# A change to a kernel

A Trainium2 kernel in raw Bass. Each change is traced through the code before it is run; then its result is given, and at the end why.

## The inputs

From the reference program:

~~~python
kernel_name = 'mk_decoder_preln_d1_seqx_r8_6795c0'
~~~

The reference program's inputs, by name, type and shape:

~~~text
x: float32 [128, 64, 128]
ctx_1024: float32 [128, 64, 128]
mask_BxS2_if1: int32 [128, 64]
L0_attn_Wq: float32 [128, 128]
L0_attn_Wk: float32 [128, 128]
L0_attn_Wv: float32 [128, 128]
L0_attn_Wo: float32 [128, 128]
L0_ffn_ln_scale: float32 [128]
L0_ffn_ln_bias: float32 [128]
L0_ffn_gate_w: float32 [8, 128]
L0_ffn_Wg: float32 [8, 128, 256]
L0_ffn_Wu: float32 [8, 128, 256]
L0_ffn_Wd: float32 [8, 256, 128]
L0_ffn_sWg: float32 [128, 256]
L0_ffn_sWu: float32 [128, 256]
L0_ffn_sWd: float32 [256, 128]
~~~

## The kernel

This version passes the check below. Parts that the changes do not touch are left out, as marked.

~~~python
import numpy as np
import concourse.bass as bass
from concourse import mybir
from contextlib import ExitStack
F32 = mybir.dt.float32
BF16 = mybir.dt.bfloat16
F32R = mybir.dt.float32r
I32 = mybir.dt.int32
ALU = mybir.AluOpType
ACT = mybir.ActivationFunctionType
AX = mybir.AxisListType.X
P = 128
SEQS, T, D = 128, 64, 128
TOKENS = SEQS * T
H, DH = 16, 8
HALF = DH // 2
TILES = TOKENS // P
GT = 4
GROUPS = TILES // GT
# ... lines 20 to 28 left out
SHARED_FROM = GROUPS + 2
BEHIND = 4
RING = 4
E, INTER, TOP = 8, 256, 2
# ... lines 33 to 40 left out
PARTS = (EARLY, GROUPS - EARLY)
PART_TILES = [(TOP * GN * n + E * (P - 1)) // P for n in PARTS]
# ... lines 43 to 45 left out
PART_SPARE = [m - TOP * GT * n for m, n in zip(PART_TILES, PARTS)]
PART_ROWS = [E * r + m * P for r, m in zip(REGIONS, PART_SPARE)]
PART_AT = (0, PART_ROWS[0])
EARLY_SUM, SUM_EVERY = PART_FIRST[1] + UNROLL - 1, 3
ROWS = sum(PART_ROWS)
ROW = D + 2
NOWHERE = 1 << 20
LAG = 6
E_RING = 6
TILE_BITS = 7
C_STEPS = 21
X_FIRST = 4 * GT
# ... lines 58 to 63 stand in the diff
CONST_AT = dict(zip(CONST, np.cumsum([0, *CONST.values()])[:-1].tolist()))
CONST_N = sum(CONST.values())
def shape_constants():
    c = np.zeros((P, CONST_N), np.float32)
# ... lines 68 to 70 left out
    part("ident")[:] = np.eye(P)
    part("late")[:] = np.where((p % T)[:, None] < np.arange(T)[None, :], NEVER, 0.0)
    inv = np.float32(10000.0) ** (-np.arange(HALF, dtype=np.float32) / np.float32(HALF))
    ang = (p % T).astype(np.float32)[:, None] * inv[None, :].astype(np.float32)
    part("cos")[:] = np.cos(ang)
    part("turn")[:] = np.concatenate([-np.sin(ang), np.sin(ang)], axis=1)
    part("row")[:] = (p // DH % RH)[:, None] == np.arange(RH)[None, :]
    part("half")[:] = (p // T)[:, None] == np.arange(C)[None, :]
# ... lines 79 to 81 left out
    n = np.arange(GT * TOP)
    part("place")[:] = p[:, None] + (n // TOP * P + n % TOP * TOKENS)[None, :]
# ... lines 84 to 87 left out
def on(g):
    return not isinstance(g, int) or 0 <= g < GROUPS
def since(g, first):
    return not isinstance(g, int) or g >= first
def decoder_block(nc, x, ctx, mask, wq, wk, wv, wo, ln_scale, ln_bias, gate_w, wg, wu, wd, swg, swu, swd,
                  consts, out):
    routed = nc.dram_tensor("routed", [ROWS, ROW], F32, kind="Internal").ap()
    mixed = nc.dram_tensor("mixed", [TOP * TOKENS, D], F32, kind="Internal").ap()
    with ExitStack() as stack:
        def sb(name, shape, dt=F32):
            room_of[name] = -(-nc.sbuf_base // SB_ALIGN) * SB_ALIGN
            return stack.enter_context(nc.sbuf_tensor(name, shape, dt))
# ... lines 100 to 104 left out
        banks = [pair[:, n * 512:(n + 1) * 512] for pair in (pair_x, pair_y) for n in range(2)]\
            + [stack.enter_context(nc.psum_tensor(f"bank{n}", [P, 512], F32)) for n in range(4, 8)]
        A_O, B_O, FRONT0, FRONT1 = 4, 5, 6, 7
        S_UP, S_O = ((0, 1), (2, 3)), (4, 5)
        F_UP, F_HT, F_X, F_O = (0, 1, 2), (3, 4), 6, (5, 7)
        X = sb("X", [P, TILES, D])
        xfT = sb("xfT", [P, TOKENS])
        con = sb("con", [P, CONST_N])
        wqkvT = sb("wqkvT", [P, 3 * D])
# ... lines 114 to 120 left out
        before = sb("before", [P, P], BF16)
# ... lines 122 to 129 left out
        ident, late, cos, turn, row, halves, order = (
            const(n) for n in ("ident", "late", "cos", "turn", "row", "half", "order"))
# ... lines 132 to 135 left out
        a_xn = sb("a_xn", [P, GT, D])
        a_xnT = sb("a_xnT", [P, GN])
        qk = sb("qk", [P, GT * 2 * D])
        rot = sb("rot", [P, GT * 2 * D])
        phi = sb("phi", [P, GT * 2 * D])
# ... lines 141 to 148 left out
        a_y = sb("a_y", [P, GT, D])
# ... lines 150 to 154 left out
        b_xn = sb("b_xn", [P, GT, D])
        ctxP = sb("ctxP", [P, GT, D])
        ctxD = sb("ctxD", [P, GS, D])
        maskB = sb("maskB", [P, GN], I32)
# ... lines 159 to 164 left out
        ExT = sb("ExT", [P, 2, 2, R // 2, C, T])
        b_rec = sb("b_rec", [P, 2, R * C])
        c_stat = sb("c_stat", [P, GT, 6])
        c_mv = sb("c_mv", [P, GT, 2])
# ... lines 169 to 175 stand in the diff
        c_min = sb("c_min", [P, TOP, GT])
        c_pick = sb("c_pick", [P, TOP, GT, E])
        c_sel = sb("c_sel", [P, GT, E], BF16)
        c_m = sb("c_m", [P, GT])
        c_best = sb("c_best", [P, TOP, GT])
# ... lines 181 to 187 stand in the diff
        tick = sb("tick", [P, 2])
        t_cnt = sb("t_cnt", [1, len(PARTS) * E])
        t_int = sb("t_int", [1, len(PARTS) * E], I32)
        t_nt = sb("t_nt", [1, len(PARTS) * E])
# ... lines 192 to 196 left out
        t_pad = sb("t_pad", [1, len(PARTS) * E], I32)
        t_expert = sb("t_expert", [1, TILE_MAX], I32)
        t_row = sb("t_row", [1, TILE_MAX], I32)
# ... lines 200 to 207 left out
        f_x = in_room_of("ExT", "f_x", [P, UNROLL, ROW], F32)
# ... lines 209 to 216 left out
        f_y = in_room_of("Ex", "f_y", [P, UNROLL, D], F32)
        y_in = Cblk[:].rearrange("p m b i c r q e -> p (m b i c r q e)")
        y_in2 = Kblk[:].rearrange("p m s r n -> p (m s r n)")
        names = """w_in x_in0 x_in1 x_in2 con_in s_in ffw_in set_z set_ps set_cp set_ps2 set_d
            a_st a_ag a_pw a_rsd a_xnd a_xnT_ps a_xnTd a_qk_ps a_qkd a_v_ps a_vd a_r2 a_r1 a_mn a_ex a_ph
            a_qT_ps a_kT_ps a_qb a_s a_am a_av a_dn a_rc a_yd a_yT_ps a_yTd a_o a_x1
# ... lines 223 to 235 stand in the diff
        block = stack.enter_context(nc.Block())
        tok = x.rearrange("(t s) k d -> (s k) t d", s=2)
        tok_out = out.rearrange("(t s) k d -> (s k) t d", s=2)
        ctx_v = ctx.rearrange("b k d -> k b d")
        ctx_p = ctx.rearrange("(t s) k d -> (s k) t d", s=2)
        mixed_v = mixed.rearrange("(o t p) d -> o p t d", o=TOP, p=P)
        def group(i):
            return bass.ds(i * GT, GT)
        def steps(step):
            for s in range(-3, GROUPS + BEHIND + 1):
# ... lines 246 to 250 left out
        def s_is_last(s):
            return isinstance(s, int) and s == GROUPS + BEHIND - 1
# ... lines 253 to 265 left out
        def _(sp):
# ... lines 267 to 274 left out
            def load_ctx(j):
                sp.dma_start(ctxP[:, :, :], ctx_p[:, group(j), :]).then_inc(S["b_in"], 16)
                for half in range(2):
                    sp.dma_start(ctxD[half * T:(half + 1) * T, :, :],
                                 ctx_v[:, bass.ds(j * GS, GS), :]).then_inc(S["b_in"], 16)
                sp.dma_start(maskB[:, :], mask[bass.ds(j * GS, GS), :].rearrange("b k -> (b k)")
                             .rearrange("(o n) -> o n", o=1).to_broadcast([P, GN])).then_inc(S["b_in"], 16)
# ... lines 282 to 288 left out
            for at, r, spare in zip(PART_AT, REGIONS, PART_SPARE):
                sp.dma_start(routed[at + E * r:at + E * r + spare * P, :].rearrange("(n p) f -> p n f", p=P),
                             pad[:, :].rearrange("p (o f) -> p o f", o=1).to_broadcast([P, spare, ROW]))\
                    .then_inc(S["t_spare"], 16)
            with sp.Fori(1, GROUPS) as j:
# ... lines 294 to 299 left out
            sp.wait_ge(S["a_s"], NP * GROUPS)
            sp.wait_ge(S["b_s"], NP * GROUPS)
# ... lines 302 to 306 left out
            def pad_lists(part):
                for e in range(E):
# ... lines 309 to 311 left out
                    sp.dma_start(routed[bass.ds(at, P), :], pad[:, :]).then_inc(S["t_padded"], 16)
            def load_tile(n):
                t, u = divmod(n, UNROLL)
                at = sp.value_load(t_row[0:1, n:n + 1], min_val=0, max_val=ROWS - P)
                if t:
                    sp.wait_ge(f_out[u], 16 * t)
                sp.dma_start(f_x[:, u, :], routed[bass.ds(at, P), :]).then_inc(f_in[u], 16)
# ... lines 319 to 327 left out
                sp.wait_ge(S["y_sum"], i + 1)
                sp.dma_start(tok_out[:, group(i), :], X[:, group(i), :]).then_inc(S["y_st"], 16)
            sp.wait_ge(S["t_ch"], 1)
            pad_lists(0)
# ... lines 332 to 339 stand in the diff
            for n in range(UNROLL, TILE_MAX):
                if n == PART_FIRST[1]:
                    sp.wait_ge(S["t_padded"], 16 * E * len(PARTS))
# ... lines 343 to 355 left out
            for i in range(EARLY, GROUPS):
                load_mixed(i)
            sp.wait_ge(S["y_st"], 16 * GROUPS)
        @block.tensor
        def _(pe):
            pe.wait_ge(S["con_in"], 16)
            pe.wait_ge(S["w_in"], 7 * 16)
            for n in range(4):
                pe.transpose(banks[0][:, n * D:(n + 1) * D], a_xn[:, n, :], ident)
            pe.transpose(banks[1][:, 0:E], b_xn[0:E, 0, :], ident[0:E, 0:E]).then_inc(S["set_ps"], 1)
# ... lines 366 to 369 left out
            def a_norm_T(f, d):
# ... lines 371 to 373 left out
                elif since(f, 1):
                    pe.wait_ge(S["a_ph"], 2 * f)
                for t in range(GT):
                    ins = pe.transpose(banks[FRONT0][:, t * P:(t + 1) * P], a_xn[:, t, :], ident)
                ins.then_inc(S["a_xnT_ps"], 1)
            def a_project(f, h):
                if on(h):
                    pe.wait_ge(S["b_cTd"], h + 1)
                elif f >= 1:
                    pe.wait_ge(S["a_ph"], 2 * f)
                pe.wait_ge(S["a_xnTd"], f + 1)
                for m, bank in enumerate((FRONT1, FRONT0)):
                    for t in range(2):
                        n = 2 * m + t
                        ins = pe.matmul(banks[bank][:, t * 2 * D:(t + 1) * 2 * D], a_xnT[:, n * P:(n + 1) * P],
                                        wqkvT[:, 0:2 * D], start=True, stop=True)
                    ins.then_inc(S["a_qk_ps"], 1)
            def a_project_v(f):
                pe.wait_ge(S["a_qkd"], 2 * f + 1)
# ... lines 393 to 407 left out
            def a_q_T(f, h, c):
                pe.wait_ge(S["a_r1"], f + 1)
                pe.wait_ge(S["a_r2"], 2 * f + 2)
# ... lines 411 to 416 left out
                turned_T(FRONT1, 0).then_inc(S["a_qT_ps"], 1)
            def a_k_T(f, h, d):
                if on(d):
                    pe.wait_ge(S["c_read"], d + 1)
                elif on(h):
                    pe.wait_ge(S["a_yTd"], h + 1)
                turned_T(FRONT0, 1).then_inc(S["a_kT_ps"], 1)
            def a_mask_first(a, j):
# ... lines 425 to 431 left out
                for i in range(2):
                    half = slice(i * T, (i + 1) * T)
# ... lines 434 to 436 left out
            def b_mask_first(b, j, par):
# ... lines 438 to 443 left out
                for i in range(2):
                    half = slice(i * T, (i + 1) * T)
# ... lines 446 to 488 left out
            def a_out_T(h, f, d):
                pe.wait_ge(S["a_yd"], 2 * h + 2)
                if on(f):
                    pe.wait_ge(S["a_qkd"], 2 * f + 2)
# ... lines 493 to 507 left out
            def b_ctx_T(h, a):
# ... lines 509 to 513 left out
                for b in range(GS // 2):
                    ins = pe.transpose(banks[FRONT1][:, b * P:(b + 1) * P], ctxP[:, b, :], ident)
                ins.then_inc(S["b_cT_ps"], 1)
            def b_norm_T(h, f):
# ... lines 518 to 520 left out
                for t in range(GT):
                    ins = pe.transpose(banks[FRONT1][:, t * P:(t + 1) * P], b_xn[:, t, :], ident)
                ins.then_inc(S["b_qT_ps"], 1)
            def b_probs_T(b, j, a, a_j):
# ... lines 525 to 529 left out
                for s in range(2):
                    for rp in range(R // 2):
                        ins = pe.transpose(banks[s][:, rp * P:(rp + 1) * P],
                                           Ex[:, j % 2, rp // 2, s, rp % 2 * 2:rp % 2 * 2 + 2, :]
                                           .rearrange("p r n -> p (r n)"), ident)
                ins.then_inc(S["b_eT_ps"], 1)
            def b_values(b, j, par):
# ... lines 537 to 539 left out
                elif j == 0:
                    pe.wait_ge(S["b_cb"], 4 * b + 4)
                    if since(b, 1):
                        pe.wait_ge(S["b_yd"], 2 * b)
                for n in range(R):
                    i, c, r = n // RH, n // 2 % C, n % 2
                    at = j % 2 * H * E9 + n * 2 * E9
# ... lines 547 to 550 left out
                                        start=True, stop=True)
                ins.then_inc(S["b_av"], 1)
            def c_norm_T(c, h, par):
                pe.wait_ge(S["c_xf"], GT * c + GT)
# ... lines 555 to 561 stand in the diff
                    pe.wait_ge(S["a_ph"], 2 * f + 2)
                elif on(d):
                    pe.wait_ge(S["c_read"], d + 1)
                pe.wait_ge(S["c_xfTd"], c + 1)
# ... lines 566 to 569 left out
            def c_positions(d, h):
# ... lines 571 to 576 left out
                for t in range(GT - 1):
                    later = GT - 1 - t
                    pe.matmul(bank[:, (t + 1) * E:GT * E], ones[:, :],
                              c_sel[:, t:t + 1, :].to_broadcast([P, later, E]), start=False, stop=False,
# ... lines 581 to 584 left out
                ins.then_inc(S["c_ps"], 1)
            def s_up(i):
                if i == 0:
                    pe.wait_ge(S["s_in"], 3 * 16)
                    pe.wait_ge(S["w_lo"], 1)
                    pe.wait_ge(S["a_yd"], 2 * GROUPS)
                    pe.wait_ge(S["b_eTd"], NP * GROUPS)
# ... lines 592 to 601 left out
            def s_down(i):
# ... lines 603 to 605 left out
                else:
                    pe.wait_ge(S["b_yd"], 2 * GROUPS)
                for t in range(GT):
                    for c in range(CH):
                        ins = pe.matmul(banks[S_O[i % 2]][:, t * D:(t + 1) * D], s_h[:, i % 2, c, t * P:(t + 1) * P],
                                        shared_down_w[:, c, :], start=(c == 0), stop=(c == CH - 1))
                ins.then_inc(S["s_dn"], 1)
            def step(s, par):
                f, a, h, b, c, d = s + 1, s, s - 1, s - 2, s - 3, s - BEHIND
                odd = 1 - par
# ... lines 616 to 659 left out
            pe.wait_ge(S["s_ac"], GROUPS)
# ... lines 661 to 663 left out
            def tile_T(t, u):
# ... lines 665 to 668 left out
                pe.transpose(banks[F_X][:, 0:P], f_x[:, u, 0:D], ident).then_inc(S["f_xT_ps"], 1)
# ... lines 670 to 712 left out
        def _(act):
            act.wait_ge(S["set_ps"], 1)
            act.copy(wqkvT[:, :], banks[0][:, 0:3 * D]).then_inc(S["set_cp"], 1)
            act.copy(woT[:, :], banks[0][:, 3 * D:4 * D]).then_inc(S["set_cp"], 1)
            act.wait_ge(S["set_ps2"], 1)
            act.mul(gate_sum[:, :], banks[1][:, E:2 * E], -1.0).then_inc(S["set_cp"], 1)
            def normalise(i, src, rs, nm, dst, s_rs, s_xn):
                act.wait_ge(s_rs, i + 1)
                for t in range(GT):
                    act.activation(dst(t), src(t), ACT.Identity, bias=nm[:, t:t + 1], scale=rs[:, t:t + 1]).then_inc(s_xn, 1)
            def x_tile(i):
                return lambda t: X[:, bass.ds(i * GT + t, 1), :].rearrange("p o d -> p (o d)")
# ... lines 725 to 728 left out
            def a_norm_evac(f):
                act.wait_ge(S["a_xnT_ps"], f + 1)
                act.copy(a_xnT[:, :], banks[FRONT0][:, :]).then_inc(S["a_xnTd"], 1)
            def a_qk_evac(f):
                if since(f, 1):
                    act.wait_ge(S["a_ph"], 2 * f)
                for m, bank in enumerate((FRONT1, FRONT0)):
                    act.wait_ge(S["a_qk_ps"], 2 * f + m + 1)
                    act.copy(qk[:, m * GN:(m + 1) * GN], banks[bank][:, :]).then_inc(S["a_qkd"], 1)
            def a_v_evac(f, par):
# ... lines 739 to 743 left out
                for c in range(C):
                    rows = slice(c * T, (c + 1) * T)
                    act.copy(Vblk[rows, par, :, :, c, 0:DH],
                             banks[FRONT1][rows, :].rearrange("p (b r e) -> p b r e", r=R, e=DH))\
                        .then_inc(S["a_vd"], 1)
            def a_exp(f):
                for m, (bank, s_T) in enumerate(((FRONT1, S["a_qT_ps"]), (FRONT0, S["a_kT_ps"]))):
# ... lines 751 to 755 left out
            def a_out_evac(h):
                act.wait_ge(S["a_yT_ps"], h + 1)
                act.copy(a_yT[:, :], banks[FRONT0][:, :]).then_inc(S["a_yTd"], 1)
            def a_mask(a, j):
                act.wait_ge(S["a_s"], NP * a + j + 1)
                if since(a, 1) or j >= 2:
# ... lines 762 to 764 left out
            def b_context(h, par, i):
                act.wait_ge(S["b_in"], B_LOADS * 16 * (h + 1))
                if since(h, 2):
                    act.wait_ge(S["b_av"], NP * (h - 1))
                src = ctxD[:, :, :].rearrange("p b (i r q e) -> p i q b r e", i=2, q=2, e=DH)
                for q in range(2):
                    act.activation(Cblk[:, par, :, i, :, :, q, 0:DH].rearrange("p b c r e -> p b (c r) e"), src[:, i, q],
                                   ACT.Copy, scale=halves[:, q:q + 1])\
                        .then_inc(S["b_cb"], 1)
            def b_norm(h):
                if since(h, 1):
                    act.wait_ge(S["b_qT_ps"], h)
                normalise(h, x_tile(h), b_rs, b_nm, lambda t: b_xn[:, t, :], S["b_rsd"], S["b_xnd"])
            def b_norm_evac(h, par):
                act.wait_ge(S["b_qT_ps"], h + 1)
                if since(h, 2):
                    act.wait_ge(S["b_s"], NP * (h - 1))
                act.copy(Qt[:, par, :], banks[FRONT1][:, :]).then_inc(S["b_qcd"], 1)
# ... lines 783 to 785 left out
                act.activation(probs, probs, ACT.Exp, scale=SCALE).then_inc(S["b_e"], 1)
            def b_probs_evac(b, j):
                act.wait_ge(S["b_eT_ps"], NP * b + j + 1)
                if since(b, 1) or j >= 2:
# ... lines 790 to 804 stand in the diff
                    act.activation(c_e[:, t, :], c_p[:, t, :], ACT.Exp, scale=-1.0, bias=c_min[:, 0, t:t + 1]).then_inc(S["c_ex"], 1)
            def s_high(i):
                if i >= 2:
                    act.wait_ge(S["s_up"], CH * (i - 1))
                else:
                    act.wait_ge(S["a_ph"], 2 * GROUPS)
                act.wait_ge(S["c_xfTd"], i + 1)
                act.copy(s_x_hi[:, i % 2, :], xfT[:, i * GN:(i + 1) * GN]).then_inc(S["s_xh"], 1)
# ... lines 813 to 818 left out
            def step(s, par):
                e, f, a, h, b, c, d = s + 2, s + 1, s, s - 1, s - 2, s - 3, s - BEHIND
                odd = 1 - par
                for k in range(GS):
# ... lines 823 to 827 left out
                    if k == 5 and on(c):
                        c_norm_evac(c, odd)
# ... lines 830 to 837 left out
                    if k == 3 and on(c):
                        c_norm(c, odd)
                    if k == 5 and on(f):
                        a_exp(f)
                    if k == 7 and on(h):
                        b_norm_evac(h, odd)
# ... lines 844 to 847 left out
                    if k == 7 and on(c):
                        c_second_row(c, odd)
                    if shared_of(s, k) + 1 in range(GROUPS):
                        s_high(shared_of(s, k) + 1)
                    if shared_of(s, k) in range(GROUPS):
# ... lines 853 to 860 left out
            act.wait_ge(S["s_ac"], GROUPS)
            def tile_T_evac(t, u):
# ... lines 863 to 866 left out
                act.copy(f_xT_hi[:, u % 3, :], banks[F_X][:, 0:P]).then_inc(S["f_xTd"], 1)
# ... lines 868 to 870 left out
            def tile_end(t, u):
                act.wait_ge(S["f_dn"], t * UNROLL + u + 1)
                act.activation(f_y[:, u, :], banks[F_O[(t * UNROLL + u) % 2]][:, 0:D], ACT.Copy, scale=f_x[:, u, D:D + 1]).then_inc(S["f_yd"], 1)
# ... lines 874 to 883 left out
        def _(pool):
# ... lines 885 to 895 left out
            rows = row.rearrange("p (s r o) -> p s r o", s=1, o=1).to_broadcast([P, 2, RH, T])
            def rsqrt(i, mv, rs, nm, s_ag, s_pw, s_rs, s_xn):
                pool.wait_ge(s_ag, GT * i + GT)
                if since(i, 1):
                    pool.wait_ge(s_xn, GT * i)
                pool.tensor_tensor(rs[:, :], mv[:, :, 1], epsilon[:, :], ALU.add).then_inc(s_pw, 1)
                pool.tensor_tensor(nm[:, :], mv[:, :, 0], minus_one[:, :], ALU.mult).then_inc(s_pw, 1)
# ... lines 903 to 905 left out
                pool.tensor_tensor(nm[:, :], nm[:, :], rs[:, :], ALU.mult).then_inc(s_rs, 1)
            def c_variance(c):
                pool.wait_ge(S["c_rsd"], c + 1)
                pool.tensor_tensor(c_rs2[:, :], c_mv[:, :, 1], c_rs[:, :], ALU.mult).then_inc(S["c_v1"], 1)
                pool.wait_ge(S["c_v1"], c + 1)
                pool.tensor_tensor(c_rs2[:, :], c_rs2[:, :], c_rs[:, :], ALU.mult).then_inc(S["c_v2"], 1)
# ... lines 912 to 915 left out
            def build(dst, src, j):
                both = src[:, 2 * j * T:2 * (j + 1) * T].rearrange("p (s r n) -> p s r n", s=2, r=1)
                return pool.tensor_tensor(dst[:, j, :, :, :], both.to_broadcast([P, 2, RH, T]), rows, ALU.mult)
            def a_block(g, j, par):
                if j == 0:
                    pool.wait_ge(S["a_ph"], 2 * g + 1)
                if since(g, 1):
                    pool.wait_ge(S["a_s"], NP * (g - 1) + j + 1)
                build(Qblk, qT[:, par, :], j).then_inc(S["a_qb"], 1)
            def b_block(g, j, par):
                if j == 0:
                    pool.wait_ge(S["b_cTd"], g + 1)
                if since(g, 1):
                    pool.wait_ge(S["b_s"], NP * (g - 1) + j + 1)
                build(Kblk, ctxT[:, par, :], j).then_inc(S["b_kb"], 1)
# ... lines 931 to 959 stand in the diff
                pool.wait_ge(S["a_vd"], C * GROUPS)
                pool.tensor_copy(shared_up_hi[:, :, :], shared_up_w[:, :, :]).then_inc(S["w_hi"], 1)
                pool.wait_ge(S["w_hi"], 1)
                pool.tensor_tensor(shared_up_lo[:, :, :], shared_up_w[:, :, :], shared_up_hi[:, :, :], ALU.subtract)\
                    .then_inc(S["w_lo"], 1)
            def split_weights(e):
                pool.wait_ge(S["ffw_in"], (2 + CH) * 16)
                pool.wait_ge(S["s_up"], CH * (WUP_N // GN))
                pool.tensor_copy(wup_hi[:, e, :, :], wup[:, e]).then_inc(S["w_hi"], 1)
                pool.wait_ge(S["w_hi"], e + 2)
                pool.tensor_tensor(wup_lo[:, e, :, :], wup[:, e], wup_hi[:, e, :, :], ALU.subtract).then_inc(S["w_lo"], 1)
# ... lines 971 to 988 stand in the diff
                    if k == 3 and on(e) and not s_before(s, -1):
# ... lines 990 to 1004 stand in the diff
                        for n in range(max(3 * (k - 2), 0), min(3 * (k - 1), E)):
                            split_weights(n)
            pool.wait_ge(S["set_z"], SET_ZERO - 1)
            rsqrt(0, a_mv, a_rs, a_nm, S["a_ag"], S["a_pw"], S["a_rsd"], S["a_xnd"])
            pool.wait_ge(S["con_in"], 16)
            for m in range(2):
                for c in range(C):
                    mark = halves[:, c:c + 1].rearrange("p (a o) -> p a o", o=1)
                    pool.tensor_copy(Vblk[:, m, :, :, c, DH], mark.to_broadcast([P, GS, R]))
                    for q in range(2):
                        mark = halves[:, q:q + 1].rearrange("p (a o) -> p a o", o=1)
                        ins = pool.tensor_copy(Cblk[:, m, :, :, c, :, q, DH],
                                               mark.rearrange("p (b i) r -> p b i r", i=1).to_broadcast([P, GS, 2, RH // 2]))
            ins.then_inc(S["set_z"], 1)
            steps(step)
            def tile_scatter(t, u):
                pool.wait_ge(S["f_yd"], t * UNROLL + u + 1)
                pool.indirect_dma_start(mixed[:, :],
                                        bass.IndirectOffsetOnAxis(ap=f_x[:, u, D + 1:D + 2].bitcast(I32), axis=0),
                                        f_y[:, u, :], None, bounds_check=TOP * TOKENS - 1, oob_is_err=False)\
# ... lines 1025 to 1031 left out
        def _(dve):
            def statistics(i, src, stat, mv, s_st, s_ag, s_rs):
                for t in range(GT):
                    dve.bn_stats(stat[:, t, :], src(t)).then_inc(s_st, 1)
                dve.wait_ge(s_st, GT * i + GT)
                if since(i, 1):
# ... lines 1038 to 1040 left out
            def x_tile(i):
                return lambda t: X[:, bass.ds(i * GT + t, 1), :].rearrange("p o d -> p (o d)")
            def a_statistics(f):
                dve.wait_ge(S["x_in2" if since(f, X_FIRST // GT) else "x_in1" if f else "x_in0"], 16)
                statistics(f, x_tile(f), a_stat, a_mv, S["a_st"], S["a_ag"], S["a_rsd"])
            def a_rotate(f):
                dve.wait_ge(S["a_qkd"], 2 * f + 2)
                n = GT * 2 * H * 2
                dve.tensor_tensor(rot[:, :].rearrange("p (n f) -> p n f", f=HALF),
                                  qk[:, :].rearrange("p (n f) -> p n f", f=HALF),
                                  cos.rearrange("p (o f) -> p o f", o=1).to_broadcast([P, n, HALF]), ALU.mult)\
                    .then_inc(S["a_r1"], 1)
            def a_feature(f, par):
                dve.wait_ge(S["a_ex"], f + 1)
                if since(f, 2):
                    dve.wait_ge(S["a_qb"], NP * (f - 1))
                    dve.wait_ge(S["a_s"], NP * (f - 1))
                for m, (bank, dst) in enumerate(((FRONT1, qT[:, par, :]), (FRONT0, Kt[:, par, :]))):
                    dve.scalar_tensor_tensor(dst, banks[bank][:, :], 0.0, qk[:, m * GN:(m + 1) * GN], ALU.max, ALU.add)\
                        .then_inc(S["a_ph"], 1)
            def a_divide(g, m):
# ... lines 1062 to 1069 left out
                dve.tensor_tensor(a_y[:, 2 * m:2 * m + 2, :].rearrange("p t (n e) -> p t n e", e=DH), num[:, :, :, 0:DH],
                                  a_rec[:, :, :].rearrange("p t (n o) -> p t n o", o=1).to_broadcast([P, 2, H, DH]),
                                  ALU.mult).then_inc(S["a_yd"], 1)
# ... lines 1073 to 1097 left out
            def b_divide(g, m):
# ... lines 1099 to 1103 left out
                dve.tensor_tensor(quotient, quotient,
                                  b_rec[:, :, :].rearrange("p t (n o) -> p t n o", o=1).to_broadcast([P, 2, H, DH]),
                                  ALU.mult).then_inc(S["b_qt"], 1)
                dve.wait_ge(S["b_qt"], 2 * g + m + 1)
                xs = X[:, bass.ds(g * GT + 2 * m, 2), :].rearrange("p t (n e) -> p t n e", e=DH)
# ... lines 1109 to 1111 left out
            def c_statistics(c):
                statistics(c, x_tile(c), c_stat, c_mv, S["c_st"], S["c_ag"], S["c_rsd"])
            def per_token(v):
                return v.rearrange("p (t o) -> p t o", o=1).to_broadcast([P, GT, E])
            def per_expert(v):
                return v.rearrange("p (o e) -> p o e", o=1).to_broadcast([P, GT, E])
            def c_chain(c):
                def chain(ins, n):
                    ins.then_inc(S["c_ch"], 1)
                    dve.wait_ge(S["c_ch"], C_STEPS * c + n)
                return chain
            hit = c_hit[:, 0, :, :]
            def c_softmax(c):
                chain = c_chain(c)
# ... lines 1126 to 1128 left out
                chain(dve.tensor_tensor(c_p[:, :, :], logits, per_token(c_rs2[:, :]), ALU.mult), 1)
                chain(dve.tensor_tensor(c_p[:, :, :], per_expert(gate_sum[:, :]), c_p[:, :, :], ALU.subtract), 2)
                chain(dve.tensor_reduce(c_min[:, 0, :], c_p[:, :, :], AX, ALU.min), 3)
            def c_pick_of(src, n, chain, at):
                chain(dve.tensor_tensor(hit, src, per_token(c_min[:, n, :]), ALU.is_equal), at)
                chain(dve.tensor_tensor(hit, hit, per_expert(order), ALU.mult), at + 1)
                chain(dve.tensor_reduce(c_m[:, :], hit, AX, ALU.max), at + 2)
                chain(dve.tensor_tensor(c_pick[:, n, :, :], per_expert(order), per_token(c_m[:, :]), ALU.is_equal), at + 3)
            def c_first(d):
                chain = c_chain(d)
                c_pick_of(c_p[:, :, :], 0, chain, 4)
                chain(dve.scalar_tensor_tensor(c_t[:, :, :], c_pick[:, 0, :, :], TAKEN, c_p[:, :, :], ALU.mult, ALU.add), 8)
            def c_second(d):
                chain = c_chain(d)
                chain(dve.tensor_reduce(c_min[:, 1, :], c_t[:, :, :], AX, ALU.min), 9)
                c_pick_of(c_t[:, :, :], 1, chain, 10)
                dve.tensor_tensor(c_sel[:, :, :], c_pick[:, 0, :, :], c_pick[:, 1, :, :], ALU.add).then_inc(S["c_seld"], 1)
            def c_weights(d, par):
                chain = c_chain(d)
                dve.wait_ge(S["c_ex"], GT * d + GT)
                chain(dve.tensor_reduce(c_m[:, :], c_e[:, :, :], AX, ALU.add), 14)
                chain(dve.tensor_tensor(c_hit[:, :, :, :], c_pick[:, :, :, :],
                                        c_e[:, :, :].rearrange("p (o t) e -> p o t e", o=1).to_broadcast([P, TOP, GT, E]),
                                        ALU.mult), 15)
                chain(dve.tensor_reduce(c_best[:, :, :], c_hit[:, :, :, :], AX, ALU.add), 16)
# ... lines 1154 to 1162 stand in the diff
                dve.wait_ge(S["c_ps"], d + 1)
                bank = banks[FRONT0]
                lists = int(d >= EARLY) * E
                base = c_base[:, lists:lists + E]
                dve.tensor_tensor(c_pos[:, :, :], bank[:, 0:GT * E].rearrange("p (t e) -> p t e", e=E),
                                  per_expert(base), ALU.add).then_inc(S["c_posd"], 1)
                dve.wait_ge(S["c_posd"], d + 1)
                dve.tensor_tensor(base, base, bank[:, GT * E:(GT + 1) * E], ALU.add).then_inc(S["c_read"], 1)
                dve.tensor_tensor(c_hit[:, :, :, :], c_pick[:, :, :, :],
                                  c_pos[:, :, :].rearrange("p (o t) e -> p o t e", o=1).to_broadcast([P, TOP, GT, E]),
                                  ALU.mult).then_inc(S["c_hitd"], 1)
                dve.wait_ge(S["c_hitd"], d + 1)
# ... lines 1175 to 1181 stand in the diff
                ins.then_inc(S["t_ch"], 1)
                dve.wait_ge(S["t_ch"], links[0])
            by_list = [1, len(PARTS), E, E]
            def tiles_per_expert():
                dve.wait_ge(S["c_read"], GROUPS)
# ... lines 1187 to 1192 left out
                link(dve.tensor_tensor(t_sq[:, :, :, :], upto.to_broadcast(by_list),
                                       t_nt[:, :].rearrange("p (n o e) -> p n o e", n=len(PARTS), o=1).to_broadcast(by_list),
                                       ALU.mult))
                link(dve.tensor_reduce(t_end[:, :].rearrange("p (n a) -> p n a", n=len(PARTS)), t_sq[:, :, :, :], AX, ALU.add))
            def tiles(stage):
                for part, (first, count) in enumerate(zip(PART_FIRST, PART_TILES)):
# ... lines 1199 to 1201 left out
                    def by_list_of(v):
                        return v[:, part * E:(part + 1) * E].rearrange("p (o e) -> p o e", o=1).to_broadcast(by_tile)
                    if stage == 0:
                        tile_n = const("tile")[0:1, here].rearrange("p (n o) -> p n o", o=1)
                        link(dve.tensor_tensor(ge, tile_n.to_broadcast(by_tile), by_list_of(t_end), ALU.is_ge))
                        link(dve.tensor_reduce(t_e[:, here], ge, AX, ALU.add))
                    elif stage == 1:
                        link(dve.tensor_tensor(ge, ge, by_list_of(t_nt), ALU.mult))
                        link(dve.tensor_reduce(t_st[:, here], ge, AX, ALU.add))
                    else:
                        link(dve.tensor_tensor(t_st[:, here], const("tile_row")[0:1, here], t_st[:, here], ALU.subtract))
                        link(dve.tensor_scalar(t_st[:, here], t_st[:, here], float(P), None, ALU.mult))
                        link(dve.scalar_tensor_tensor(t_row[:, here], t_e[:, here], float(REGIONS[part]), t_st[:, here],
                                                      ALU.mult, ALU.add))
# ... lines 1216 to 1223 left out
            def s_hidden(i):
                for c in range(CH):
                    dve.wait_ge(S["s_si"], i * CH + c + 1)
                    dve.tensor_tensor(s_h[:, i % 2, c, :], s_sg[:, c, :], banks[S_UP[c][1]][:, :], ALU.mult)\
# ... lines 1228 to 1233 left out
            def step(s, par):
                e, f, a, h, b, c, d = s + 2, s + 1, s, s - 1, s - 2, s - 3, s - BEHIND
                odd = 1 - par
# ... lines 1237 to 1285 left out
            dve.memset(pad[:, D + 1:D + 2].bitcast(I32), NOWHERE).then_inc(S["set_d"], 1)
            dve.wait_ge(S["con_in"], 16)
            dve.tensor_copy(before[:, :], const("before")).then_inc(S["set_d"], 1)
            dve.tensor_copy(never[:, :, :], late.rearrange("p (o n) -> p o n", o=1).to_broadcast([P, C, T]))\
                .then_inc(S["set_d"], 1)
            dve.tensor_tensor(query[:, :], ident[:, 0:T], ident[:, T:2 * T], ALU.add).then_inc(S["set_d"], 1)
# ... lines 1292 to 1295 left out
            dve.tensor_scalar(gateT[:, :], banks[1][:, 0:E], lnp[:, 0:1], None, ALU.mult).then_inc(S["set_d"], 1)
            dve.tensor_scalar(rot[:, P:P + E], banks[1][:, 0:E], lnp[:, 1:2], None, ALU.mult).then_inc(S["set_d"], 1)
# ... lines 1298 to 1306 left out
            def hidden(t, u):
                dve.wait_ge(S["f_si"], t * UNROLL + u + 1)
                dve.tensor_tensor(f_h[:, u % 3, :], f_sg[:, u % 3, :], banks[F_UP[u % 3]][:, INTER:2 * INTER],
                                  ALU.mult).then_inc(S["f_hd"], 1)
# ... lines 1311 to 1355 left out
~~~

## The check

Each version is built for the chip and then run in the instruction-level simulator with its race detector on. The run must end, and the outputs must be finite and agree with the reference within bounds. A version can fail by a data race, a semaphore race, a deadlock, NaN or inf, wrong values, a read of memory that it has not written, or a refusal by the build. The simulator fills memory that was never written with NaN and refuses most reads of bytes that still belong to an earlier tile.

## Change 1, to the kernel above

~~~diff
--- before.py
+++ after.py
@@ -58,6 +58,7 @@
 B_LOADS = 4
 SET_ZERO, SET_DVE = 10, 8
 Y_RING = 4
+C_RING = 3
 SB_ALIGN = 32
 CONST = {"ident": P, "late": T, "cos": HALF, "turn": C * HALF, "row": RH, "half": C, "order": E, "before": P,
          "region": len(PARTS) * E, "place": GT * TOP, "upto": E * E, "tile": TILE_MAX, "tile_row": TILE_MAX}
@@ -169,7 +170,7 @@
         c_rs = sb("c_rs", [P, GT])
         c_nm = sb("c_nm", [P, GT])
         c_rs2 = sb("c_rs2", [P, GT])
-        c_row = sb("c_row", [P, 2, GT, TOP, ROW])
+        c_row = sb("c_row", [P, C_RING, GT, TOP, ROW])
         c_p = sb("c_p", [P, GT, E])
         c_t = sb("c_t", [P, GT, E])
         c_e = sb("c_e", [P, GT, E])
@@ -181,7 +182,7 @@
         c_pos = sb("c_pos", [P, GT, E])
         c_hit = sb("c_hit", [P, TOP, GT, E])
         c_at = sb("c_at", [P, GT, TOP])
-        c_idx = sb("c_idx", [P, 2, GT, TOP], I32)
+        c_idx = sb("c_idx", [P, C_RING, GT, TOP], I32)
         c_place = sb("c_place", [P, GT, TOP])
         c_base = sb("c_base", [P, len(PARTS) * E])
         pad = sb("pad", [P, ROW])
@@ -223,13 +224,13 @@
             b_st b_ag b_pw b_rsd b_xnd b_qT_ps b_qcd b_in b_cT_ps b_cTd b_bi b_kb b_cb b_s b_mx b_sb
             b_e b_eT_ps b_eTd b_av b_rc b_qt b_yd
             c_st c_ag c_pw c_rsd c_xf c_cp c_v1 c_v2 c_ve2 c_rsd2 c_xfT_ps c_xfTd c_lg_ps c_ch c_ex c_seld
-            c_ps c_posd c_hitd c_atd c_read c_idxd c_tick c_sc0 c_sc1
+            c_ps c_posd c_hitd c_atd c_read c_idxd c_tick c_sc0 c_sc1 c_sc2
             t_ch t_done t_spare t_padded
             s_xh s_xl s_up s_si s_hd s_dn s_ac
             f_xT_ps f_xTd f_xTl w_hi w_lo f_up f_si f_hd f_hT_ps f_hTd f_dn f_yd
             y_ad y_sum y_st""".split()
         S = {n: stack.enter_context(nc.semaphore(n)) for n in names}
-        c_sc = [S["c_sc0"], S["c_sc1"]]
+        c_sc = [S["c_sc0"], S["c_sc1"], S["c_sc2"]]
         f_in = [stack.enter_context(nc.semaphore(f"f_in{u}")) for u in range(UNROLL)]
         f_out = [stack.enter_context(nc.semaphore(f"f_out{u}")) for u in range(UNROLL)]
         y_ld = [stack.enter_context(nc.semaphore(f"y_ld{u}")) for u in range(Y_RING)]
@@ -332,8 +333,8 @@
             sp.wait_ge(S["t_done"], 1)
             sp.wait_ge(S["t_padded"], 16 * E)
             sp.wait_ge(S["t_spare"], 16 * len(PARTS))
-            for m in range(2):
-                sp.wait_ge(c_sc[m], 16 * GT * TOP * (GROUPS // 2))
+            for m in range(C_RING):
+                sp.wait_ge(c_sc[m], 16 * GT * TOP * len(range(m, GROUPS, C_RING)))
             for n in range(UNROLL):
                 load_tile(n)
             pad_lists(1)
@@ -555,7 +556,7 @@
                 if on(h):
                     pe.wait_ge(S["a_x1"], h + 1)
                 for t in range(GT):
-                    ins = pe.transpose(banks[FRONT1][:, t * P:(t + 1) * P], c_row[:, par, t, 0, 0:D], ident)
+                    ins = pe.transpose(banks[FRONT1][:, t * P:(t + 1) * P], c_row[:, c % C_RING, t, 0, 0:D], ident)
                 ins.then_inc(S["c_xfT_ps"], 1)
             def c_logits(c, f, d):
                 if on(f):
@@ -790,15 +791,15 @@
                     act.wait_ge(S["b_av"], NP * b + j - 1)
                 act.copy(ExT[:, j % 2].rearrange("p s r c q -> p (s r c q)"), pair_x[:, :]).then_inc(S["b_eTd"], 1)
             def c_norm(c, par):
-                if since(c, 2):
-                    act.wait_ge(c_sc[par], 16 * TOP * GT // 2 * (c - par))
-                normalise(c, x_tile(c), c_rs, c_nm, lambda t: c_row[:, par, t, 0, 0:D], S["c_rsd"], S["c_xf"])
+                if since(c, C_RING):
+                    act.wait_ge(c_sc[c % C_RING], 16 * TOP * GT * (c // C_RING))
+                normalise(c, x_tile(c), c_rs, c_nm, lambda t: c_row[:, c % C_RING, t, 0, 0:D], S["c_rsd"], S["c_xf"])
             def c_norm_evac(c, par):
                 act.wait_ge(S["c_xfT_ps"], c + 1)
                 act.copy(xfT[:, c * GN:(c + 1) * GN], banks[FRONT1][:, :]).then_inc(S["c_xfTd"], 1)
             def c_second_row(c, par):
                 act.wait_ge(S["c_xf"], GT * c + GT)
-                act.copy(c_row[:, par, :, 1, 0:D], c_row[:, par, :, 0, 0:D]).then_inc(S["c_cp"], 1)
+                act.copy(c_row[:, c % C_RING, :, 1, 0:D], c_row[:, c % C_RING, :, 0, 0:D]).then_inc(S["c_cp"], 1)
             def c_exp(c):
                 act.wait_ge(S["c_ch"], C_STEPS * c + 3)
                 for t in range(GT):
@@ -931,29 +932,28 @@
             def b_bias(h, par):
                 pool.tensor_scalar(bias[:, par, :], maskB[:, :], 0.0, MASKED, ALU.is_equal, ALU.mult)\
                     .then_inc(S["b_bi"], 1)
-            def a_rope(f):
-                pool.wait_ge(S["a_qkd"], 2 * f + 2)
-                if since(f, 1):
-                    pool.wait_ge(S["a_kT_ps"], f)
+            def a_rope(f, half):
+                if half == 0:
+                    pool.wait_ge(S["a_qkd"], 2 * f + 2)
+                    if since(f, 1):
+                        pool.wait_ge(S["a_kT_ps"], f)
                 src = qk[:, :].rearrange("p (n s f) -> p n s f", s=2, f=HALF)
                 dst = phi[:, :].rearrange("p (n s f) -> p n s f", s=2, f=HALF)
-                for half in range(2):
-                    pool.tensor_tensor(dst[:, :, half, :], src[:, :, 1 - half, :],
-                                       turn[:, half * HALF:(half + 1) * HALF].rearrange("p (o f) -> p o f", o=1)
-                                       .to_broadcast([P, GT * 2 * H, HALF]),
-                                       ALU.mult).then_inc(S["a_r2"], 1)
-            def c_scatter(d, par, t):
-                if t == 0:
+                pool.tensor_tensor(dst[:, :, half, :], src[:, :, 1 - half, :],
+                                   turn[:, half * HALF:(half + 1) * HALF].rearrange("p (o f) -> p o f", o=1)
+                                   .to_broadcast([P, GT * 2 * H, HALF]),
+                                   ALU.mult).then_inc(S["a_r2"], 1)
+            def c_scatter(d, par, t, n):
+                if t == 0 and n == 0:
                     pool.wait_ge(S["c_idxd"], d + 1)
                     pool.wait_ge(S["c_cp"], d + 1)
                     pool.wait_ge(S["c_ch"], C_STEPS * d + C_STEPS)
                     if since(d, 1):
                         pool.wait_ge(S["c_tick"], d)
                     carry_wait(1).then_inc(S["c_tick"], 1)
-                for n in range(TOP):
-                    pool.indirect_dma_start(routed[:, :], bass.IndirectOffsetOnAxis(ap=c_idx[:, par, t, n:n + 1], axis=0),
-                                            c_row[:, par, t, n, :], None, bounds_check=ROWS - 1, oob_is_err=False)\
-                        .then_inc(c_sc[par], 16)
+                pool.indirect_dma_start(routed[:, :], bass.IndirectOffsetOnAxis(ap=c_idx[:, d % C_RING, t, n:n + 1], axis=0),
+                                        c_row[:, d % C_RING, t, n, :], None, bounds_check=ROWS - 1, oob_is_err=False)\
+                    .then_inc(c_sc[d % C_RING], 16)
             def split_shared_weights():
                 pool.wait_ge(S["s_in"], 3 * 16)
                 pool.wait_ge(S["a_xnT_ps"], GROUPS)
@@ -971,18 +971,31 @@
             def step(s, par):
                 e, f, a, h, b, c, d = s + 2, s + 1, s, s - 1, s - 2, s - 3, s - BEHIND
                 odd = 1 - par
+                between = on(d - 1) and not s_is_last(s - 1)
+                scattered = on(d) and not s_is_last(s)
                 for k in range(GS):
-                    if k in (0, 2) and on(a):
-                        a_block(a, 2 + k // 2, par)
+                    if k == 0 and on(a):
+                        a_block(a, 2, par)
+                    if k == 0 and between:
+                        c_scatter(d - 1, odd, 1, 1)
                     if k == 0 and on(b):
                         b_block(b, 3, par)
-                    if k == 2 and on(f):
-                        a_rope(f)
+                    if k == 0 and between:
+                        c_scatter(d - 1, odd, 2, 0)
+                    if k == 0 and on(a):
+                        a_block(a, 3, par)
+                    if k == 0 and between:
+                        c_scatter(d - 1, odd, 2, 1)
+                    for half in range(2):
+                        if k == 2 and on(f):
+                            a_rope(f, half)
+                        if k == 2 and between:
+                            c_scatter(d - 1, odd, 3, half)
                     if k == 2 and on(c):
                         rsqrt(c, c_mv, c_rs, c_nm, S["c_ag"], S["c_pw"], S["c_rsd"], S["c_xf"])
                     if k == 4 and on(c):
                         c_variance(c)
-                    if k in (3, 5, 7) and on(h):
+                    if k in (3, 5) and on(h):
                         b_block(h, k // 2 - 1, odd)
                     if k == 3 and on(h):
                         b_bias(h, odd)
@@ -990,15 +1003,15 @@
                         rsqrt(e, a_mv, a_rs, a_nm, S["a_ag"], S["a_pw"], S["a_rsd"], S["a_xnd"])
                     if k == 5 and on(h):
                         rsqrt(h, b_mv, b_rs, b_nm, S["b_ag"], S["b_pw"], S["b_rsd"], S["b_xnd"])
-                    if k in (6, 7) and on(f):
-                        a_block(f, k - 6, odd)
-                    if k < 2 and on(d - 1) and not s_is_last(s - 1):
-                        c_scatter(d - 1, odd, k + 2)
-                    if s_is_last(s):
-                        for t in range(GT if k == 1 else 0):
-                            c_scatter(d, par, t)
-                    elif k >= 6 and on(d):
-                        c_scatter(d, par, k - 6)
+                    for n in range(2):
+                        if k == 6 and on(f):
+                            a_block(f, n, odd)
+                        if k == 6 and scattered:
+                            c_scatter(d, par, 0, n)
+                    if k == 7 and on(h):
+                        b_block(h, 2, odd)
+                    if k == 7 and scattered:
+                        c_scatter(d, par, 1, 0)
                     if isinstance(s, int) and s == GROUPS and k == GS - 1:
                         split_shared_weights()
                     if s_is_last(s):
@@ -1154,9 +1167,9 @@
                 chain(dve.scalar_tensor_tensor(c_m[:, :], c_m[:, :], TOP_EPS, c_best[:, 0, :], ALU.mult, ALU.add), 17)
                 chain(dve.tensor_tensor(c_m[:, :], c_m[:, :], c_best[:, 1, :], ALU.add), 18)
                 chain(dve.reciprocal(c_m[:, :], c_m[:, :]), 19)
-                dve.tensor_tensor(c_row[:, par, :, :, D].rearrange("p t n -> p n t"), c_best[:, :, :],
+                dve.tensor_tensor(c_row[:, d % C_RING, :, :, D].rearrange("p t n -> p n t"), c_best[:, :, :],
                                   c_m[:, :].rearrange("p (o t) -> p o t", o=1).to_broadcast([P, TOP, GT]), ALU.mult)
-                chain(dve.tensor_copy(c_row[:, par, :, :, D + 1:ROW].bitcast(I32).rearrange("p t n o -> p t (n o)"),
+                chain(dve.tensor_copy(c_row[:, d % C_RING, :, :, D + 1:ROW].bitcast(I32).rearrange("p t n o -> p t (n o)"),
                                       c_place[:, :, :]), 20)
                 chain(dve.tensor_scalar(c_place[:, :, :], c_place[:, :, :], float(GN), None, ALU.add), C_STEPS)
             def c_index(d, par):
@@ -1175,7 +1188,7 @@
                 dve.tensor_reduce(c_at[:, :, :].rearrange("p t n -> p n t"), c_hit[:, :, :, :], AX, ALU.add)\
                     .then_inc(S["c_atd"], 1)
                 dve.wait_ge(S["c_atd"], d + 1)
-                dve.tensor_copy(c_idx[:, par, :, :], c_at[:, :, :]).then_inc(S["c_idxd"], 1)
+                dve.tensor_copy(c_idx[:, d % C_RING, :, :], c_at[:, :, :]).then_inc(S["c_idxd"], 1)
             links = [0]
             def link(ins):
                 links[0] += 1
~~~

### Trace

1. The diff, hunk by hunk.
 - Constants: `C_RING = 3` is new.
 - Buffers: `c_row` goes from 2 to 3 slots of [GT, TOP, ROW], and `c_idx` from 2 to 3 slots of [GT, TOP].
 - Semaphores: `c_sc2` is added and `c_sc` gets three entries.
 - SP: the waits on `c_sc[m]` before `load_tile` become per-slot counts over `len(range(m, GROUPS, C_RING))`.
 - PE: `c_norm_T` reads `c_row[:, c % C_RING, ...]`.
 - ACT: `c_norm` waits on `c_sc[c % C_RING]`; `c_norm` and `c_second_row` use the slot `c % C_RING`.
 - Pool helpers: `a_rope` handles one half per call; `c_scatter` issues one indirect DMA per call, on slot `d % C_RING`.
 - Pool `step`: `a_block`, `b_block`, `a_rope` and `c_scatter` are reordered under the flags `between` and `scattered`. The `s_is_last` scatter loop is deleted.
 - DVE: `c_weights` and `c_index` write slot `d % C_RING`.

2. Constants. `TOKENS` = 128·64 = 8192, `TILES` = 64, `GT` = 4, so `GROUPS` = 16. `BEHIND` = 4 and `TOP` = 2. One group owes GT·TOP = 8 scatters at 16 each, which is 128 on its semaphore. `steps` runs over `range(-3, GROUPS + BEHIND + 1)`, so s goes from -3 to 20. Its body (lines 246 to 250) is left out. Printed uses such as `int(d >= EARLY)` and `xfT[:, c * GN:(c + 1) * GN]` are consistent with integer s, so `c_sc[c % C_RING]` is taken as an ordinary list index.

3. Space. `c_row` grows by 4·2·130·4 = 4160 bytes per partition and `c_idx` by 32 bytes. The total cannot be formed because many allocations are left out. Nothing printed shows an overflow.

4. Does the ring wait in `c_norm` name the right count? Group c reuses the slot of group c-3. The groups of that slot before c number c // 3, so the wait is 128·(c//3).
 - c = 3: `c_sc[0]` >= 128, which is group 0.
 - c = 7: `c_sc[1]` >= 256, which is groups 1 and 4.
 - c = 15: `c_sc[0]` >= 640, which is groups 0, 3, 6, 9 and 12.
 No later group of the same slot can add to that count before its own `c_norm`, and each wait asks for the whole sum, so partial completions of two DMAs cannot be confused. This is in keeping with the Trainium skill on DMA, where only the full 16 of each transfer means that its data landed.

5. Is that wait reachable in time? `c_norm(c)` runs at s = c + 3. Group c-3 has d = c-3 at s = c + 1 and its remaining scatters at s = c + 2, both ahead of it. For c = 15 (s = 18), group 12 finishes issuing at s = 17. This closes.

6. Do the other slot writers follow the same protection? In `c_weights(d)`, DVE waits `c_ex` >= GT·d + GT. That comes from ACT's `c_exp`, which consumes a chain on the logits of the same group, after `c_norm(d)` passed its `c_sc` wait. So the weight and place columns of `c_row[d % 3]` come after the old scatters. `c_idx[d % 3]` is written by `c_index(d)` after a wait on `c_ps`, itself downstream of `c_sel` for group d. Scatters read the slot after waits on `c_idxd`, `c_cp` and `c_ch`, each for d + 1 groups' worth. Those waits sit in the `t == 0 and n == 0` call, and Pool issues the remaining calls of the group later in its own stream. This closes.

7. Normal scatters of one group, taking d = 5 (s = 9, slot 2).
 - s = 9, k = 6: `c_scatter(d, par, 0, n)` for n = 0, 1.
 - s = 9, k = 7: `(1, 0)`.
 - s = 10, k = 0: `(1, 1)`, `(2, 0)`, `(2, 1)`.
 - s = 10, k = 2: `(3, half)` for half = 0, 1.
 That makes 8 calls with each (t, n) once, adding 128 to `c_sc[2]`. The waiting call is first. This closes for a middle group.

8. The split `a_rope`: half 0 waits on `a_qkd` and `a_kT_ps`, half 1 follows on the same engine, and both increment `a_r2`, giving 2 per group. The PE wait `S["a_r2"], 2 * f + 2` still matches. The `a_block` calls are j = 2, 3 at k = 0 and j = 0, 1 at k = 6, in the old sequence per group. `b_block(h, ·)` keeps k = 3, 5, 7 with j = 0, 1, 2, and `b_block(b, 3)` stays at k = 0. Counts on `a_qb` and `b_kb` do not change.

9. The last group, d = 15. It has d = s - 4, so s = 19. `s_is_last(s)` is true exactly for s == GROUPS + BEHIND - 1 = 19.
 - At s = 19, `scattered = on(d) and not s_is_last(s)` is False, so k = 6 and k = 7 issue nothing for it.
 - At s = 19, `between` concerns d - 1 = 14: `on(14)` and not `s_is_last(18)`, so group 14's last five calls are issued.
 - At s = 20, `between = on(d - 1) and not s_is_last(s - 1)` has d - 1 = 15, but `s_is_last(19)` is true, so it is False. `scattered` has d = 16, and `on(16)` is False.
 The old code covered this case with `for t in range(GT if k == 1 else 0): c_scatter(d, par, t)`, and the diff removes that loop.

10. Does another line issue the scatters of group 15? The body of Pool's `step` is fully printed: two hunks, the one line between them, and the `split_weights` loop after. The surviving `if s_is_last(s):` holds only `for n in range(...): split_weights(n)`. After `steps(step)` comes `tile_scatter`, which writes `mixed` from `f_y` and increments nothing shown in `c_sc`. The unchanged left-out tail cannot supply them either, since the old step already issued all 8 scatters of group 15 and the old SP wait counted exactly GROUPS // 2 groups per slot. So group 15 gets zero scatters.

11. The waiter. SP runs `sp.wait_ge(c_sc[m], 16 * GT * TOP * len(range(m, GROUPS, C_RING)))`.
 - m = 0: groups 0, 3, 6, 9, 12, 15, six in all, so 768.
 - m = 1: 1, 4, 7, 10, 13, so 640.
 - m = 2: 2, 5, 8, 11, 14, so 640.
 Slot 0 actually receives groups 0, 3, 6, 9 and 12, which is 640. SP waits for 768 and nothing remains to raise it. SP then never reaches `load_tile(n)`, so `f_in`, `f_xT_ps`, `f_dn` and `f_yd` do not advance, and Pool stops at `pool.wait_ge(S["f_yd"], ...)`.

12. Can a wrong value or an unwritten read come first? The missing rows of group 15 would be read from `routed` by the tile loads, but those lie behind the SP wait in step 11, so they are not reached.

13. Weighing. Slot arithmetic, ring waits and counts for groups 0 to 14 hold. The missing scatter of group 15 is certain on every schedule, and its first effect is SP's wait for 768 on a semaphore that ends at 640. A refusal for space cannot be excluded from the printed lines, but nothing points to it. The forecast is a hang.

Verdict before the run: it deadlocks (chance of passing: 3 in 100).

### Result

The version deadlocked.

~~~text
DeadlockException: Deadlock detected!
simulate(): machine quiescent with 15 timeline(s) still parked — deadlock:
  The program has branches, so an instruction said to be still to come may never run.
  Core 0: SP is stuck at I-240 (EventSemaphore, just before kernel.py:316): c_sc0 (Sem187) is 640 and must be >= 768. Everything found on this core that adds to it has run; PL I-20371 (DMACopy, kernel.p
~~~

## Trying a fix

Steps 9 to 11 already found this fault: Pool issues no scatter for group 15, since both flags exclude it and the deleted loop was its only issuer. `c_sc0` at 640 is five groups of 128; the SP wait for 768 needs six. The message is cut after the Pool entry I-20371.

~~~diff
--- before.py
+++ after.py
@@ -1013,4 +1013,8 @@
                     if k == 7 and scattered:
                         c_scatter(d, par, 1, 0)
+                    if k == 2 and on(d) and s_is_last(s):
+                        for t in range(GT):
+                            for n in range(TOP):
+                                c_scatter(d, par, t, n)
                     if isinstance(s, int) and s == GROUPS and k == GS - 1:
                         split_shared_weights()
~~~

At s = 19 all eight scatters of group 15 are issued once, the waiting call first, after group 14's last two and before `split_weights(0)`. `c_sc0` then reaches 768, while the guards at s = 19 and 20 prevent repeats. As before the change, Pool waits for `c_idxd` = 16 ahead of the weight split. Slots and buffers stay as they are. The remaining risk is a race or wrong value that the hang hid in the expert tiles or the interleaved scatters. Chance of passing: 91 in 100.

The patched version passed the check.

The run confirms that the patch cures the fault: the final group's rows are now written to `routed`. That no race was hidden behind the hang holds for the simulator only, since the patched version was not run on a chip. The patch gives up spreading for that group: its eight scatters go out back to back, before the first `split_weights` call, so none is interleaved with the weight splitting. No other printed place needs mending.

## Why change 1 failed

A wait on a completion count needs as many increments issued as it names, and the final group counts like any other. Before the change, the removed loop `for t in range(GT if k == 1 else 0):` supplied that group's share within the last step, which is why the guards on `s_is_last` could safely leave it out elsewhere.

A chip would be harmed too (not run): by the code, SP waits for a count that nothing raises its semaphore to, and the debugging page of the Trainium skill lists unsatisfiable waits as a cause of hangs.

The trace in hindsight. The forecast was right. Steps 9 and 11 decided it and hold. Step 10 leaned partly on left-out lines ("The unchanged left-out tail cannot supply them either"), arguing from the old code's full count; the message supports this, since everything found that adds to the semaphore had run, and the patched version, which adds only that group's scatters, passed. Step 2 took s as a plain integer although the body of `steps` is left out; the counts in the message agree with that. Step 3 left the space total open; the result settles it, because the kernel was built and simulated.

To carry over. When a change spreads a helper's calls over new places and deletes a special branch for the last step, count the calls for the last group separately and compare the sum with every final wait on that semaphore.
